# Linear attention, log attention and two routed expert feed-forward layers

A Trainium2 kernel in raw Bass, and a series of changes to it. Each change is traced through the code, then its result is given.

The kernel runs four sublayers over eight sequences of 512 tokens held in SBUF: linear attention, routed experts, log attention, and routed experts again. Each engine has its own instruction stream with a loop over batches, and the streams are pipelined: step b of the linear attention projects k and v of batch b while it finishes batch b - 1. PSUM banks have fixed roles in the linear attention: 0 and 1 hold the q products, 2 and 3 the k products, 4 holds v, 5 and 6 the sums, the numerators and, in 5, the output products, and 7 the transposes. Only semaphores order the engines. `signals` starts most counts in this phase at one batch's worth, as if a batch 0 had passed, so a wait such as `a_prod` at `4 * b` has the same form in every step.

## The inputs

The reference program's inputs, by name, type and shape:

~~~text
L0_attn_a_x: float32 [8, 512, 128]
L0_attn_a_W_qkv: float32 [128, 384]
L0_attn_a_W_out: float32 [128, 128]
L0_attn_b_w_qkv: float32 [384, 128]
L0_attn_b_w_ky: float32 [128, 128]
L0_attn_b_w_proj: float32 [128, 128]
L0_ffn_sg_w: float32 [256, 128]
L0_ffn_su_w: float32 [256, 128]
L0_ffn_sd_w: float32 [128, 256]
L0_ffn_router_w: float32 [8, 128]
L0_ffn_routing_bias: float32 [8]
L0_ffn_wg: float32 [8, 256, 128]
L0_ffn_wu: float32 [8, 256, 128]
L0_ffn_wd: float32 [8, 128, 256]
~~~

## The kernel

This version passes the check below. Parts that the changes do not touch are left out, as marked.

~~~python
from contextlib import ExitStack
import numpy as np
import concourse.bass as bass
from concourse import mybir
F32 = mybir.dt.float32
F32R = mybir.dt.float32r
ALU = mybir.AluOpType
ACT = mybir.ActivationFunctionType
AX = mybir.AxisListType
B, T, D = 8, 512, 128
H, HD = 16, 8
TT = T // 128
E, INNER = 9, 256
IC = INNER // 128
ROUTED = E - 1
SCALE = HD ** -0.5
LN_EPS = 1e-5
EPS = 1e-6
CLIP_LO, CLIP_HI = float(np.exp(np.float32(-15.0))), float(np.exp(np.float32(15.0)))
ROPE_BASE = 500000.0
GROUPS = H // 4
PARTS = 4
HALF = H // 2
OW = HALF * HD + HALF
OT = 2 * OW
def shape_constants():
# ... lines 27 to 30 left out
    cos = np.tile(np.cos(emb), (1, H)).astype(np.float32)
    sin = np.tile(np.sin(emb) * sign, (1, H)).astype(np.float32)
    tables = {
        "rope_q": np.stack([cos.T * np.float32(SCALE), sin.T * np.float32(SCALE)], 1),
        "rope_k": np.stack([cos.reshape(TT, 128, D), sin.reshape(TT, 128, D)], 0)
        .transpose(2, 0, 1, 3),
# ... lines 37 to 42 left out
    tables["minus_low"] = np.tile(np.repeat(-rows, HD, axis=0), (4, 1))
    tables["choice_rank"] = np.tile(np.arange(ROUTED, 0, -1, dtype=np.float32), (128, TT))
    return {k: np.ascontiguousarray(v, dtype=np.float32).reshape(v.shape[0], -1) for k, v in tables.items()}
CONSTANTS = {"rope_q": 2 * T, "rope_k": 2 * TT * D, "identity": 128, "same_head": D, "head_mask": H,
             "minus_low": 2,
             "choice_rank": TT * ROUTED}
WEIGHTS = {"w_qk_rot": 2 * D, "w_qkv": 3 * D, "w_out": D, "b_q": GROUPS * 128, "b_ky": GROUPS * 128,
# ... lines 50 to 52 left out
def build(nc, x_in, ins, out):
    ctx = ExitStack()
    with ctx:
        def sb(name, shape, dtype=F32):
            return ctx.enter_context(nc.sbuf_tensor(name, shape, dtype))
        def sem(name):
            return ctx.enter_context(nc.semaphore(name))
        psum = ctx.enter_context(nc.psum_tensor("psum", [128, 8, 512], F32))
        def bank(n, width=512):
            return psum[:, n, 0:width]
# ... lines 63 to 73 left out
        def xs(n, t=0, tiles=1):
            return x_res[:, bass.ds((n - 1) * (TT * D) + t * D, tiles * D)]
        starts = {engine: [] for engine in ("tensor", "vector", "scalar", "pool")}
        def signals(engine, prefix, passed=1.0, **steps):
            made = [(sem(f"{prefix}_{name}"), k) for name, k in steps.items()]
            starts[engine] += [(s, int(k * passed)) for s, k in made if int(k * passed)]
            return [s for s, _ in made]
        def start(eng, engine):
            for s, k in starts[engine]:
                eng.sem_inc(s, k)
# ... lines 84 to 98 left out
        dram_r = nc.dram_tensor("r_scratch", (H, 128), F32, kind="Internal").ap()
        loaded_x0, loaded_x, loaded_first, loaded = (sem(k) for k in ("loaded_x0", "loaded_x", "loaded_first", "loaded"))
        setup = sem("setup")
        SETUP = 4 + 2 * TT
        first_loads = ["identity", "w_qkv", "w_qk_rot", "rope_q", "rope_k", "same_head", "w_out", "head_mask"]
        rest_loads = [k for k in [*const, *w] if k not in first_loads]
        class Norm:
            def __init__(self, name, used, used_count, used_before=0):
                self.used, self.used_count, self.used_before = used, used_count, used_before
                self.stats_done, self.mean_done, self.var_ready, self.hat_ready = signals(
                    "vector", name, stats_done=TT, mean_done=TT, var_ready=1, hat_ready=TT)
                self.rstd_ready, = signals("pool", name, rstd_ready=1)
                self.turned, = signals("tensor", name, turned=1)
                self.xT_ready, = signals("scalar", name, xT_ready=1)
                self.go = sem(f"{name}_go")
            def vector_stats(self, v, n):
                for t in range(TT):
                    nc.vector.bn_stats(stats[:, t, :], xs(n, t)).then_inc(self.stats_done, 1)
                v.wait_ge(self.stats_done, n * TT + TT)
                v.wait_ge(self.hat_ready, n * TT)
                v.sem_inc(self.go, 1)
                for t in range(TT):
                    nc.vector.bn_aggr(mean_var[:, t, :], stats[:, t, :]).then_inc(self.mean_done, 1)
                v.wait_ge(self.mean_done, n * TT + TT)
                nc.vector.tensor_scalar(var_eps[:], mean_var[:, :, 1], LN_EPS, None, ALU.add).then_inc(self.var_ready, 1)
            def pool_rstd(self, p, n):
                p.wait_ge(self.var_ready, n + 1)
                nc.gpsimd.tensor_tensor(rstd[:], var_eps[:], neg_half[:], ALU.pow).then_inc(self.rstd_ready, 1)
            def vector_hat(self, v, n):
                v.wait_ge(self.rstd_ready, n + 1)
                v.wait_ge(self.turned, n)
                for t in range(TT):
                    nc.vector.tensor_scalar(x_hat[:, t, :], xs(n, t), mean_var[:, t, 0:1], rstd[:, t:t + 1],
                                            ALU.subtract, ALU.mult).then_inc(self.hat_ready, 1)
            def tensor_turn(self, pe, n, to):
                pe.wait_ge(self.hat_ready, n * TT + TT)
                pe.wait_ge(self.xT_ready, n)
                for t in range(TT):
                    mm = nc.tensor.transpose(bank(to)[:, t * 128:(t + 1) * 128], x_hat[:, t, :], ident[:])
                mm.then_inc(self.turned, 1)
            def scalar_copy(self, a, n, frm):
                a.wait_ge(self.turned, n + 1)
                a.wait_ge(self.used, n * self.used_count - self.used_before)
                nc.scalar.copy(xT[:], bank(frm)).then_inc(self.xT_ready, 1)
        def num_den(first_bank):
            return psum[:, first_bank:first_bank + 2, :].rearrange("p b (t n) -> p (b t) n", t=2)
        def after(eng, previous):
            if previous:
                x_done, count, norm = previous
                eng.wait_ge(x_done, count)
                eng.wait_ge(norm.xT_ready, B + 2)
        a_q, a_kv, a_sum, a_num, a_oT, a_y = signals("tensor", "a", q=1, kv=1, sum=1, num=1, oT=1, y=1)
        a_prod, a_rope, a_min, a_feat, a_bd, a_den, a_rec, a_o, a_x = signals(
            "vector", "a", prod=4, rope=2, min=2, feat=2, bd=2, den=1, rec=1, o=1, x=1)
        a_exp, a_v, a_oTc = signals("scalar", "a", exp=2, v=1, oTc=1)
        na = Norm("a", a_kv, 1)
        q_prod = ring_a[:, 0:2 * T].rearrange("p (a n) -> p a n", a=2)
        k_prod = ring_a[:, 2 * T:4 * T].rearrange("p (a n) -> p a n", a=2)
        q_exp, k_exp = ring_a[:, 4 * T:5 * T], ring_a[:, 5 * T:6 * T]
        q_feat, k_feat = ring_a[:, 6 * T:7 * T], ring_a[:, 7 * T:8 * T]
        v_ones = r_rows[:, 0, 0:TT * (D + 1)].rearrange("p (t n) -> p t n", t=TT)
        rope_q = ring_b[:, 0:2 * T].rearrange("p (a n) -> p a n", a=2)
        rope_k = ring_b[:, 2 * T:2 * T + 2 * TT * D].rearrange("p (a n) -> p a n", a=2)
        tiles = lambda ap: ap.rearrange("p (t n) -> p t n", t=TT)
        def a_sums(pe, b):
            pe.wait_ge(a_feat, 2 * b)
            pe.wait_ge(a_v, b)
            for t in range(TT):
                mm = nc.tensor.matmul(bank(5, D + 1), tiles(k_feat)[:, t, :], v_ones[:, t, :],
                                      start=t == 0, stop=t == TT - 1)
            mm.then_inc(a_sum, 1)
        def a_numerators(pe, b):
            pe.wait_ge(a_bd, 2 * b)
            for t in range(TT):
                mm = nc.tensor.matmul(num_den(5)[:, t, 0:D + H], tiles(q_feat)[:, t, :], kv_bd[:],
                                      start=True, stop=True)
            mm.then_inc(a_num, 1)
        def a_output(pe, b):
            pe.wait_ge(a_o, b)
            pe.wait_ge(na.xT_ready, b + 1)
            for t in range(TT):
                mm = nc.tensor.transpose(tiles(bank(7))[:, t, :], o_tok[:, t, :], ident[:])
            mm.then_inc(a_oT, 1)
            pe.wait_ge(a_oTc, b)
            for t in range(TT):
                mm = nc.tensor.matmul(tiles(bank(5))[:, t, :], oT[:, t * 128:(t + 1) * 128], w["w_out"][:],
                                      start=True, stop=True)
            mm.then_inc(a_y, 1)
        def a_project_q(pe, n):
            pe.wait_ge(na.xT_ready, n + 1)
            pe.wait_ge(a_prod, 4 * n - 2)
            nc.tensor.matmul(bank(0), w["w_qkv"][:, 0:D], xT[:], start=True, stop=True)
            nc.tensor.matmul(bank(1), w["w_qk_rot"][:, 0:D], xT[:], start=True, stop=True).then_inc(a_q, 1)
        def a_tensor_step(pe, b, ending=True):
            if ending:
                pe.wait_ge(a_x, b - 1)
                a_sums(pe, b)
            pe.wait_ge(a_prod, 4 * b)
            pe.wait_ge(a_v, b)
            for n, weight in ((2, w["w_qkv"][:, D:2 * D]), (3, w["w_qk_rot"][:, D:2 * D]), (4, w["w_qkv"][:, 2 * D:3 * D])):
                for t in range(TT):
                    mm = nc.tensor.matmul(tiles(bank(n))[:, t, :], xT[:, t * 128:(t + 1) * 128], weight,
                                          start=True, stop=True)
            mm.then_inc(a_kv, 1)
            if ending:
                a_numerators(pe, b)
                pe.wait_ge(a_oTc, b - 1)
            na.tensor_turn(pe, b + 1, 7)
            a_project_q(pe, b + 1)
            if ending:
                a_output(pe, b)
        def attn_a_tensor(pe):
            na.tensor_turn(pe, 1, 7)
            a_project_q(pe, 1)
            a_tensor_step(pe, 1, ending=False)
            with pe.Fori(2, B + 1) as b:
                a_tensor_step(pe, b)
            pe.wait_ge(a_x, B)
            a_sums(pe, B + 1)
            a_numerators(pe, B + 1)
            a_output(pe, B + 1)
        def a_keep_heads(v, b):
            v.wait_ge(a_sum, b)
            v.wait_ge(a_num, b - 1)
            nc.vector.tensor_tensor(kv_bd[:, 0:D], bank(5, D), const["same_head"][:], ALU.mult).then_inc(a_bd, 1)
            nc.vector.tensor_scalar(kv_bd[:, D:D + H], const["head_mask"][:], psum[:, 5, D:D + 1], None,
                                    ALU.mult).then_inc(a_bd, 1)
        def a_divide(v, b):
            v.wait_ge(a_num, b)
            nc.vector.tensor_scalar(den[:], num_den(5)[:, :, D:D + H], EPS, None, ALU.max).then_inc(a_den, 1)
            v.wait_ge(a_den, b)
            nc.vector.reciprocal(rec[:], den[:]).then_inc(a_rec, 1)
            v.wait_ge(a_rec, b)
            v.wait_ge(a_oT, b - 1)
            nc.vector.tensor_tensor(o_tok[:].rearrange("p t (h d) -> p t h d", d=HD),
                                    num_den(5)[:, :, 0:D].rearrange("p t (h d) -> p t h d", d=HD),
                                    rec[:].unsqueeze(3).broadcast_to([128, TT, H, HD]),
                                    ALU.mult).then_inc(a_o, 1)
        def a_add(v, b):
            v.wait_ge(a_y, b)
            nc.vector.tensor_tensor(xs(b - 1, 0, TT), bank(5), xs(b - 1, 0, TT), ALU.add).then_inc(a_x, 1)
        def a_rotate(v, b, n, prod, first_bank, table):
            v.wait_ge(a_feat, 2 * b + n - 1)
            for m in range(2):
                nc.vector.tensor_tensor(prod[:, m, :], bank(first_bank + m), table[:, m, :], ALU.mult).then_inc(a_prod, 1)
            v.wait_ge(a_prod, 4 * b + 2 * n + 2)
            nc.vector.tensor_tensor(prod[:, 0, :], prod[:, 0, :], prod[:, 1, :], ALU.add).then_inc(a_rope, 1)
            v.wait_ge(a_rope, 2 * b + n + 1)
            nc.vector.tensor_scalar((q_exp, k_exp)[n], prod[:, 0, :], 0.0, None, ALU.min).then_inc(a_min, 1)
        def a_feature(v, b, n, prod, e, feat):
            v.wait_ge(a_exp, 2 * b + n + 1)
            v.wait_ge((a_num, a_sum)[n], b)
            nc.vector.scalar_tensor_tensor(feat, prod[:, 0, :], 0.0, e, ALU.max, ALU.add).then_inc(a_feat, 1)
        def a_rotate_q(v, n):
            v.wait_ge(a_q, n + 1)
            a_rotate(v, n, 0, q_prod, 0, rope_q)
        def a_vector_step(v, b, ending=True):
            if ending:
                a_keep_heads(v, b)
            na.vector_stats(v, b + 1)
            v.wait_ge(a_kv, b + 1)
            a_rotate(v, b, 1, k_prod, 2, rope_k)
            na.vector_hat(v, b + 1)
            if ending:
                a_divide(v, b)
            a_feature(v, b, 0, q_prod, q_exp, q_feat)
            a_feature(v, b, 1, k_prod, k_exp, k_feat)
            a_rotate_q(v, b + 1)
            if ending:
                a_add(v, b)
        def attn_a_vector(v):
            na.vector_stats(v, 1)
            na.vector_hat(v, 1)
            a_rotate_q(v, 1)
            a_vector_step(v, 1, ending=False)
            with v.Fori(2, B + 1) as b:
                a_vector_step(v, b)
            a_keep_heads(v, B + 1)
            a_divide(v, B + 1)
            a_add(v, B + 1)
        def a_copy_output(a, b):
            a.wait_ge(a_oT, b)
            a.wait_ge(a_y, b - 1)
            nc.scalar.copy(oT[:], bank(7)).then_inc(a_oTc, 1)
        def a_exponential(a, b, n):
            a.wait_ge(a_min, 2 * b + n + 1)
            e = (q_exp, k_exp)[n]
            nc.scalar.activation(e, e, ACT.Exp).then_inc(a_exp, 1)
        def a_scalar_step(a, b, ending=True):
            a.wait_ge(a_kv, b + 1)
            a.wait_ge(a_sum, b)
            nc.scalar.copy(v_ones[:, :, 0:D], tiles(bank(4))).then_inc(a_v, 1)
            a_exponential(a, b, 1)
            na.scalar_copy(a, b + 1, 7)
            if ending:
                a_copy_output(a, b)
            a_exponential(a, b + 1, 0)
        def attn_a_scalar(a):
            na.scalar_copy(a, 1, 7)
            a_exponential(a, 1, 0)
            a_scalar_step(a, 1, ending=False)
            with a.Fori(2, B + 1) as b:
                a_scalar_step(a, b)
            a_copy_output(a, B + 1)
        def attn_a_pool(p):
            na.pool_rstd(p, 1)
            with p.Fori(1, B + 1) as b:
                na.pool_rstd(p, b + 1)
        silu_out = ring_a[:, 0:IC * T].rearrange("p (c n) -> p c n", c=IC)
        hidden = ring_a[:, IC * T:3 * IC * T].rearrange("p (e c n) -> p e c n", e=2, c=IC)
        w_parts = stacks[:, 0:4 * E * INNER].rearrange("p (g a e c n) -> p g a e c n", g=2, a=2, e=E, c=IC)
        w_whole = [w[k][:].rearrange("p (e c n) -> p e c n", e=E, c=IC) for k in ("w_gate", "w_up")]
        PRODUCTS = ((0, 0), (0, 1), (1, 0))
        w_down = w["w_down"][:].rearrange("p (e c n) -> p e c n", e=E, c=IC)
        by_expert = lambda ap: ap.rearrange("p (t e) -> p t e", e=ROUTED)
        spread = lambda ap: ap.unsqueeze(2).broadcast_to([128, TT, ROUTED])
        EC = E * IC
        XC = 1 + ROUTED * TT
        LINKS = 17
        class Experts:
            def __init__(self, name, previous):
                self.previous = previous
                self.logits, self.gate_up, self.y = signals("tensor", name, logits=1, gate_up=EC, y=E)
                self.logit_ready, self.chain, self.weight_ready, self.hidden, self.x = signals(
                    "vector", name, logit_ready=1, chain=LINKS, weight_ready=1, hidden=EC, x=XC)
                self.exp_ready, self.silu, self.x_high = signals("scalar", name, exp_ready=1, silu=EC, x_high=1)
                self.x_low, = signals("vector", name, x_low=1)
                self.w_high, self.w_low = signals("scalar", name, passed=0, w_high=1)[0], signals(
                    "vector", name, passed=0, w_low=1)[0]
                self.norm = Norm(name, self.logits, 1)
                self.done = (self.x, (B + 1) * XC, self.norm)
            def tensor_turn(self, pe, n):
                pe.wait_ge(self.x_low, n)
                self.norm.tensor_turn(pe, n, 6)
            def tensor(self, pe):
# ... lines 334 to 336 left out
                with pe.Fori(1, B + 1) as b:
                    pe.wait_ge(self.norm.xT_ready, b + 1)
                    pe.wait_ge(self.logit_ready, b)
                    for t in range(TT):
                        mm = nc.tensor.matmul(psum[:, 7, t * ROUTED:(t + 1) * ROUTED], xT[:, t * 128:(t + 1) * 128],
                                              w["w_router"][:], start=True, stop=True)
                    mm.then_inc(self.logits, 1)
                    pe.wait_ge(self.x_high, b + 1)
# ... lines 345 to 366 left out
            def scalar_parts(self, a, n):
                self.norm.scalar_copy(a, n, 6)
                a.wait_ge(self.gate_up, n * EC)
                nc.scalar.copy(x_high, bank(6)).then_inc(self.x_high, 1)
            def scalar(self, a):
# ... lines 372 to 376 left out
                with a.Fori(1, B + 1) as b:
                    a.wait_ge(self.logit_ready, b + 1)
                    nc.scalar.activation(route[:, 0], logit[:], ACT.Exp, scale=-1.0).then_inc(self.exp_ready, 1)
                    for e in range(E):
                        for c in range(IC):
# ... lines 382 to 385 left out
            def pool(self, p):
                after(p, self.previous)
                self.norm.pool_rstd(p, 1)
                with p.Fori(1, B + 1) as b:
                    self.norm.pool_rstd(p, b + 1)
# ... lines 391 to 431 left out
            def vector_parts(self, v, n):
                v.wait_ge(self.x_high, n + 1)
                nc.vector.tensor_tensor(x_low, bank(6), x_high.bitcast(F32), ALU.subtract).then_inc(self.x_low, 1)
            def vector(self, v):
                after(v, self.previous)
                self.norm.vector_stats(v, 1)
                self.norm.vector_hat(v, 1)
                for e in range(E):
# ... lines 440 to 444 left out
                with v.Fori(1, B + 1) as b:
# ... lines 446 to 448 left out
                                            ALU.add).then_inc(self.logit_ready, 1)
                    for e in range(E + 1):
                        if e < E:
                            for c in range(IC):
                                v.wait_ge(self.silu, b * EC + e * IC + c + 1)
                                if c == 0:
                                    v.wait_ge(self.y, b * E + max(e - 1, 0))
                                nc.vector.tensor_tensor(hidden[:, e % 2, c, :], bank(2 + c), silu_out[:, c, :],
                                                        ALU.mult).then_inc(self.hidden, 1)
                                if e < 2:
                                    n = e * IC + c
                                    self.routing(v, b, range((LINKS + 1) * n // 4, (LINKS + 1) * (n + 1) // 4))
                        if e == 4:
                            self.norm.vector_stats(v, b + 1)
                        if e == 6:
                            self.norm.vector_hat(v, b + 1)
                        if e > 0:
                            v.wait_ge(self.y, b * E + e)
                            y = tiles(bank(4 + (e - 1) % 2))
                            if e == 1:
                                nc.vector.tensor_tensor(xs(b, 0, TT), bank(4), xs(b, 0, TT), ALU.add).then_inc(self.x, 1)
                                v.wait_ge(self.weight_ready, b + 1)
                                continue
                            v.wait_ge(self.x, b * XC + 1 + (e - 2) * TT)
                            for t in range(TT):
                                nc.vector.scalar_tensor_tensor(xs(b, t), y[:, t, :], gate_weight[:, t, e - 2:e - 1],
                                                               xs(b, t), ALU.mult, ALU.add).then_inc(self.x, 1)
                        if e == E - 1:
                            self.vector_parts(v, b + 1)
        UNITS = [(k, k) for k in range(TT)] + [(k, q) for k in range(TT) for q in range(k + 1, TT)]
        NA, NB = 2 * TT, len(UNITS) // 2
        KA, KB = NA * GROUPS, NB * GROUPS
        TICKS = "B0 A0 A1 B1 A2 A3 B2 A4 A5 B3 A6 B4 A7".split()
        NT = len(TICKS)
        assert [t for t in TICKS if t[0] == "A"] == [f"A{i}" for i in range(NA)]
        A_STEPS = [(2, 0), (1, 0), (2, 1), (1, 1), (3, 0), (0, 0), (3, 1), (0, 1)]
        BUILD = {0: 0, 7: 1, 10: 2}
        HALVES = {1: (-1, 3, 0), 2: (-1, 3, 1), 3: (-1, 4, 0), 4: (-1, 4, 1), 5: (0, 0, 0), 6: (0, 0, 1), 8: (0, 1, 0), 9: (0, 1, 1), 11: (0, 2, 0), 12: (0, 2, 1)}
        STACKED = {1: 0, 7: 1, 10: 2}
        LOGS = {2: 0, 5: 1, 8: 2, 11: 3}
        POOL_STEPS = "A0 B0 A1 A2 B1 A3 Q0 A4 Q1 A5 Q2 A6 Q3 A7".split()
        TURN_R = (7, 3, 3, 3)
        LAG = 2
        POOL_FROM = 1
        RING = 4
        head_q = stacks[:, 0:H * T].rearrange("p (h n) -> p h n", h=H)
        stack_ky = stacks[:, H * T:(H + 2) * T].rearrange("p (g n) -> p g n", g=2)
        stack_k = stacks[:, (H + 2) * T:].rearrange("p (g n) -> p g n", g=GROUPS)
        high, stack_q = x_high, x_low
        exps = ring_a[:].rearrange("p (r a n) -> p r a n", r=RING, a=2)
        ring = ring_b[:].rearrange("p (r n) -> p r n", r=RING)
        half_sums = sb("half_sums", [OW, 2, T])
        exp_sums, exp_sums_eps, r_tok = (sb(k, [128, TT, 4]) for k in ("exp_sums", "exp_sums_eps", "r_tok"))
        r_rowsT = sb("r_rowsT", [TT * 4, 128])
        def zero_stacks(eng, engine, heads, zeroed):
            engine.memset(head_q[:, heads[0]:heads[1], :].bitcast(F32), 0.0).then_inc(zeroed, 1)
        class LogAttention:
            def __init__(self, previous):
                self.previous = previous
                (self.v_product, self.b_score, self.sum_b, self.num, self.oT, self.y) = signals(
                    "tensor", "b", v_product=1, b_score=KB, sum_b=KB, num=2, oT=1, y=1)
                self.a_score, = signals("tensor", "b", passed=1 / 2, a_score=KA)
                self.r_turned, = signals("tensor", "b", passed=3 / 4, r_turned=4)
                self.stack_product, = signals("tensor", "b", passed=1 / 4, stack_product=3 * GROUPS)
                (self.v_ready, self.ratio, self.den, self.rec, self.o, self.x) = signals(
                    "vector", "b", v_ready=2, ratio=KB, den=2, rec=2, o=2, x=1)
                self.clip, self.exp_sum = signals("vector", "b", passed=1 / 2, clip=KA, exp_sum=KA)
                self.sum_eps, self.r_ready = signals("vector", "b", passed=3 / 4, sum_eps=4, r_ready=4)
                self.stack, self.head_q = signals("vector", "b", passed=1 / 4, stack=3 * GROUPS, head_q=POOL_FROM * GROUPS)
                self.head_q_pool, = signals("pool", "b", passed=1 / 4, head_q_pool=(4 - POOL_FROM) * GROUPS)
                self.abs, self.ln, self.half_ready, self.oTc = signals(
                    "scalar", "b", abs=KB, ln=KB, half_ready=2, oTc=1)
                self.exp, = signals("scalar", "b", passed=1 / 2, exp=KA)
                self.r_copied, = signals("scalar", "b", passed=3 / 4, r_copied=4)
# ... lines 523 to 530 left out
            def spreads(self, b, s):
                return 16 * (4 * (b - 1) + s + 2)
            def build_product(self, pe, b, s, piece):
                if (s, piece) == (2, 1):
                    pe.wait_ge(self.x, b)
                if (s, piece) == (1, 0):
                    pe.wait_ge(self.norm.xT_ready, b + 2)
                pe.wait_ge(self.stack, b * 3 * GROUPS + 3 * s + piece)
                g = (s + 3) % GROUPS
                weight = w[("b_q", "b_ky", "b_k")[piece]]
                nc.tensor.matmul(bank(4), weight[:, g * 128:(g + 1) * 128], xT[:], start=True,
                                 stop=True).then_inc(self.stack_product, 1)
            def score(self, pe, b, s, t, alone=False):
                n = s * NT + t
# ... lines 545 to 558 left out
                if kind == "A":
                    g, (qb, pair) = (s + 2) % GROUPS, A_STEPS[i]
                    if i == 0:
                        pe.wait_ge(self.stack, b * 3 * GROUPS + 3 * s)
# ... lines 563 to 565 left out
                    for h in range(2):
                        mm = nc.tensor.matmul(bank(first + h, (qb + 1) * 128),
                                              head_q[:, 4 * g + 2 * pair + h, qb * 128:(qb + 1) * 128],
                                              stack_ky[:, (s + 1) % 2, 0:(qb + 1) * 128], start=True, stop=True)
                    mm.then_inc(self.a_score, 1)
                else:
                    for m, (kb, qb) in enumerate(UNITS[2 * i:2 * i + 2]):
                        mm = nc.tensor.matmul(bank(first + m), stack_k[:, s, kb * 128:(kb + 1) * 128],
                                              head_q[:, 4 * s:4 * s + 4, qb * 128:(qb + 1) * 128],
                                              start=True, stop=True)
                    mm.then_inc(self.b_score, 1)
            def weighted_values(self, pe, b, s, i, m):
# ... lines 578 to 587 left out
                for h in range(4):
                    mm = nc.tensor.matmul(psum[0:OW, 5 + s % GROUPS // 2, qb * 128:(qb + 1) * 128],
                                          values[:, kb, 4 * (s % GROUPS) + h, :],
                                          ring[:, (s * NB + i) % RING, m * T + h * 128:m * T + (h + 1) * 128],
                                          start=first and m == 0 and h == 0,
                                          stop=last and m == 1 and h == 3, skip_group_check=True)
                if m == 1:
                    mm.then_inc(self.sum_b, 1)
            def turn_r(self, pe, b, s):
                pe.wait_ge(self.r_ready, b * 4 + s + 1)
                pe.wait_ge(self.r_copied, b * 4 + s)
                if s == 0:
                    pe.wait_ge(self.v_ready, 2 * b + 2)
                if s == 1:
                    pe.wait_ge(self.norm.xT_ready, b + 2)
                if s == 2:
                    pe.wait_ge(self.oTc, b)
                nc.tensor.transpose(psum[0:TT * 4, 7, 0:128], r_tok[:].rearrange("p t h -> p (t h)"),
                                    ident[:]).then_inc(self.r_turned, 1)
            def turn_half(self, pe, b, half, chain=True):
                if half == 0:
                    pe.wait_ge(self.half_ready, 2 * b)
                    pe.wait_ge(self.r_copied, 4 * b + (2 if chain else 0))
                else:
                    pe.wait_ge(self.o, 2 * b - 1)
                for t in range(TT):
                    mm = nc.tensor.transpose(bank(7)[:, t * OW:(t + 1) * OW], half_sums[:, half, t * 128:(t + 1) * 128],
                                             ident[0:OW, 0:OW])
                mm.then_inc(self.num, 1)
            def turn_output(self, pe, b):
                pe.wait_ge(self.o, 2 * b)
                for t in range(TT):
                    mm = nc.tensor.transpose(tiles(bank(7))[:, t, :], o_tok[:, t, :], ident[:])
                mm.then_inc(self.oT, 1)
            def project(self, pe, b, pieces):
                pe.wait_ge(self.oTc, b)
                pe.wait_ge(self.stack, b * 3 * GROUPS + pieces)
                for t in range(TT):
                    mm = nc.tensor.matmul(tiles(bank(4))[:, t, :], oT[:, t * 128:(t + 1) * 128], w["b_proj"][:],
                                          start=True, stop=True)
                mm.then_inc(self.y, 1)
            def tensor_slot(self, pe, b, s, stage_b=True, stage_a=True, chain=True, ending=True):
                for t, tick in enumerate(TICKS):
                    if (stage_a if tick[0] == "A" else stage_b):
# ... lines 632 to 649 left out
                    if ending and s == 2 and t == 3:
                        self.project(pe, b, 2 * 3 + 1)
            def tensor_batch(self, pe, b, ending=True):
                pe.wait_ge(self.r_copied, b * 4)
                for t in range(TT):
                    mm = nc.tensor.matmul(tiles(bank(7))[:, t, :], xT[:, t * 128:(t + 1) * 128],
                                          w["b_v"][:], start=True, stop=True)
                mm.then_inc(self.v_product, 1)
                for s in range(GROUPS):
                    self.tensor_slot(pe, b, s, ending=ending)
# ... lines 660 to 675 left out
            def logarithm(self, a, b, s, i):
                a.wait_ge(self.ratio, b * KB + s * NB + i + 1)
                r = ring[:, (s * NB + i) % RING, :]
                nc.scalar.activation(r, r, ACT.Ln, bias=1.0).then_inc(self.ln, 1)
            def scalar_slot(self, a, b, s, stage_b=True, stage_a=True, chain=True, ending=True):
                for t, tick in enumerate(TICKS):
                    kind, i = tick[0], int(tick[1])
                    first = 2 * ((s * NT + t) % 2)
                    if kind == "A" and stage_a:
                        a.wait_ge(self.a_score, b * KA + s * NA + i + 1)
                        a.wait_ge(self.exp_sum, b * KA + s * NA + i + 1 - RING)
                        width = (A_STEPS[i][0] + 1) * 128
                        nc.scalar.activation(exps[:, i % RING, :, 0:width], psum[:, first:first + 2, 0:width],
                                             ACT.Exp, scale=SCALE).then_inc(self.exp, 1)
                    if kind == "B" and stage_b:
                        step = s * NB + i
# ... lines 692 to 717 left out
            def copy_half(self, a, b, half):
                a.wait_ge(self.sum_b, b * KB + (half + 1) * KB // 2)
                a.wait_ge(self.num, 2 * b)
                nc.scalar.copy(half_sums[:, half, :], psum[0:OW, 5 + half, :]).then_inc(self.half_ready, 1)
            def copy_output(self, a, b):
                a.wait_ge(self.oT, b)
                a.wait_ge(self.y, b - 1)
                nc.scalar.copy(oT[:], bank(7)).then_inc(self.oTc, 1)
# ... lines 726 to 759 left out
            def sum_exps(self, v, b, s, i):
                qb, pair = A_STEPS[i]
                v.wait_ge(self.mask_a, b * KA + s * NA + i + 1)
                nc.vector.tensor_reduce(exp_sums[:, qb, 2 * pair:2 * pair + 2],
                                        exps[:, i % RING, :, 0:(qb + 1) * 128], AX.X, ALU.add).then_inc(self.exp_sum, 1)
            def copy_values(self, v, b, half):
                for t in range(TT):
                    dst = diagonal(values[:, t, half * HALF:(half + 1) * HALF, :].rearrange("p h n -> p (h n)"))
                    ins = nc.vector.tensor_copy(dst, psum[:, 7, t * D + half * HALF * HD:t * D + (half + 1) * HALF * HD]
                                                .rearrange("p (h d) -> p h d", d=HD))
                ins.then_inc(self.v_ready, 1)
# ... lines 771 to 786 left out
            def add_output(self, v, b):
                v.wait_ge(self.y, b)
                nc.vector.tensor_tensor(xs(b - 1, 0, TT), bank(4), xs(b - 1, 0, TT), ALU.add).then_inc(self.x, 1)
            def vector_slot(self, v, b, s, stage_b=True, stage_a=True, chain=True, ending=True):
                if chain:
                    for i in range(NA - LAG, NA):
# ... lines 793 to 798 left out
                for t, tick in enumerate(TICKS):
                    kind, i = tick[0], int(tick[1])
                    if kind == "A" and stage_a:
                        e = exps[:, i % RING, :, 0:(A_STEPS[i][0] + 1) * 128]
                        v.wait_ge(self.exp, b * KA + s * NA + i + 1)
                        nc.vector.tensor_scalar(e, e, CLIP_HI, CLIP_LO, ALU.min, ALU.max).then_inc(self.clip, 1)
                        if i >= LAG:
                            self.sum_exps(v, b, s, i - LAG)
                    if kind == "B" and stage_b:
# ... lines 808 to 815 left out
                        ins.then_inc(self.ratio, 1)
                    if t in STACKED:
                        self.build_stack(v, b, s, STACKED[t])
                    if not stage_b:
                        continue
                    if t == 2 and s == 0:
                        self.norm.vector_stats(v, b + 1)
                    if t == 6 and s == 0:
                        self.norm.vector_hat(v, b + 1)
# ... lines 825 to 831 left out
            def vector(self, v):
                after(v, self.previous)
                self.norm.vector_stats(v, 1)
                self.norm.vector_hat(v, 1)
                zero_stacks(v, nc.vector, (H // 2, H), self.zeroed_vector)
# ... lines 837 to 847 left out
                self.add_output(v, B + 1)
            def vector_batch(self, v, b, ending=True):
                v.wait_ge(self.v_product, b + 1)
                v.wait_ge(self.sum_b, b * KB - NB)
                self.copy_values(v, b, 0)
                for s in range(GROUPS):
                    self.vector_slot(v, b, s, ending=ending)
            def copy_q(self, p, b, s, j):
                if j == POOL_FROM:
                    p.wait_ge(self.stack, b * 3 * GROUPS + 3 * s + 1)
                    p.sem_inc(self.go, 1)
                    p.wait_ge(self.b_score, b * KB + s * NB)
                    p.sem_inc(self.go, 1)
                rows = slice(32 * j, 32 * (j + 1))
                nc.gpsimd.tensor_copy(head_q[rows, 4 * ((s + 3) % GROUPS) + j, :], stack_q[rows, :].bitcast(F32)
                                      ).then_inc(self.head_q_pool, 1)
            def pool_slot(self, p, b, s, stage_b=True, stage_a=True):
                before, last_a, last_q = None, None, None
                for tick in POOL_STEPS:
# ... lines 867 to 886 left out
                    if kind == "A" and stage_a:
                        p.wait_ge(self.clip, b * KA + s * NA + i + 1)
                        p.sem_inc(self.go, 1)
                        qb = A_STEPS[i][0]
                        e = exps[:, i % RING, :, qb * 128:(qb + 1) * 128]
                        nc.gpsimd.affine_select(out=e, in_=e, pattern=[[0, 2], [-1, 128]], compare_op=ALU.is_ge,
# ... lines 893 to 901 left out
            def pool(self, p):
                after(p, self.previous)
                self.norm.pool_rstd(p, 1)
                zero_stacks(p, nc.gpsimd, (0, H // 2), self.zeroed_pool)
                p.wait_ge(self.zeroed_pool, 1)
                p.wait_ge(self.zeroed_vector, 1)
                self.pool_slot(p, 0, 1, stage_b=False, stage_a=False)
                self.pool_slot(p, 0, 2, stage_b=False)
                self.pool_slot(p, 0, 3, stage_b=False)
                with p.Fori(1, B + 1) as b:
                    for s in range(GROUPS):
                        self.pool_slot(p, b, s)
# ... lines 914 to 927 left out
            def sync(self, sp):
                after(sp, self.previous)
                self.spread_r(sp, 0, 3, first=True)
                with sp.Fori(1, B + 1) as b:
                    for s in range(GROUPS):
                        self.spread_r(sp, b, s)
                sp.wait_ge(self.spread, 16 * (4 * B + 1))
        def diagonal(ap):
            return bass.AP(ap.tensor, ap.offset, [ap.ap[0], [OW + HD, HALF], [1, HD]])
        ffn_1 = Experts("f1", (a_x, B + 1, na))
        log_attn = LogAttention(ffn_1.done)
        ffn_2 = Experts("f2", log_attn.done)
# ... lines 940 to 942 left out
        def _(s):
            def load(name, signal):
                dst = {"rope_q": ring_b[:, 0:2 * T], "rope_k": ring_b[:, 2 * T:2 * T + 2 * TT * D]}.get(name)
                if dst is None:
                    dst = (const[name] if name in const else w[name])[:]
                s.dma_start(dst, ins[name]).then_inc(signal, 16)
# ... lines 949 to 984 left out
        def _(v):
            start(v, "vector")
            v.wait_ge(setup, SETUP)
            v.wait_ge(loaded_x0, 16)
            v.wait_ge(loaded_first, 16 * len(first_loads))
            v.wait_ge(loaded_x, 16 * (B - 1))
            attn_a_vector(v)
            v.wait_ge(loaded, 16 * len(rest_loads))
            ffn_1.vector(v)
            log_attn.vector(v)
            ffn_2.vector(v)
        @block.scalar
        def _(a):
            start(a, "scalar")
            a.wait_ge(setup, SETUP)
            attn_a_scalar(a)
            a.wait_ge(loaded, 16 * len(rest_loads))
            ffn_1.scalar(a)
            log_attn.scalar(a)
            ffn_2.scalar(a)
        @block.tensor
        def _(pe):
            start(pe, "tensor")
            pe.wait_ge(setup, SETUP)
            pe.wait_ge(loaded_first, 16 * len(first_loads))
            attn_a_tensor(pe)
            pe.wait_ge(loaded, 16 * len(rest_loads))
            ffn_1.tensor(pe)
            log_attn.tensor(pe)
            ffn_2.tensor(pe)
def lay_out(inputs):
    w_qkv = inputs["L0_attn_a_W_qkv"]
    turned = np.arange(D).reshape(H, 2, HD // 2)[:, ::-1].reshape(-1)
    stacked = np.tile(np.arange(D).reshape(H, 1, HD), (1, PARTS, 1)).reshape(-1)
    def with_shared(shared, routed):
        return np.concatenate([shared[None], routed], 0)
# ... lines 1021 to 1023 left out
    laid = {
# ... lines 1025 to 1036 left out
        "router_bias": np.tile(inputs["L0_ffn_routing_bias"], (128, TT)),
    }
    return {k: np.ascontiguousarray(v) for k, v in laid.items()}
def kernel(**inputs):
    from concourse import bacc
    from concourse.bass_utils import run_bass_kernel_spmd
    inputs = {k: np.asarray(v) for k, v in inputs.items()}
    arrays = {"x": np.ascontiguousarray(inputs["L0_attn_a_x"].reshape(B * T, D)), **shape_constants(), **lay_out(inputs)}
    nc = bacc.Bacc("TRN2", target_bir_lowering=False, num_devices=1)
    dram = {k: nc.dram_tensor(f"in_{k}", a.shape, mybir.dt.from_np(a.dtype), kind="ExternalInput").ap()
            for k, a in arrays.items()}
    out = nc.dram_tensor("out", (B * T, D), F32, kind="ExternalOutput").ap()
    build(nc, dram["x"], dram, out)
    result = run_bass_kernel_spmd(nc, [{f"in_{k}": a for k, a in arrays.items()}], core_ids=[0])
    return result.results[0]["out"].reshape(B, T, D)
~~~

## The check

Each version is built for the chip and then run in the instruction-level simulator with its race detector on. The run must end, and the outputs must be finite and agree with the reference within bounds. A version can fail by a data race (a PSUM bank conflict among them), a semaphore race, a deadlock, NaN or inf, wrong values, a read of memory that it has not written, or a refusal by the build. The simulator fills memory that was never written with NaN and refuses most reads of bytes that still belong to an earlier tile.

## Change 1, to the kernel above

~~~diff
--- before.py
+++ after.py
@@ -184,16 +184,14 @@
                 mm = nc.tensor.matmul(tiles(bank(5))[:, t, :], oT[:, t * 128:(t + 1) * 128], w["w_out"][:],
                                       start=True, stop=True)
             mm.then_inc(a_y, 1)
-        def a_project_q(pe, n):
-            pe.wait_ge(na.xT_ready, n + 1)
-            pe.wait_ge(a_prod, 4 * n - 2)
+        def a_tensor_step(pe, b, ending=True):
+            pe.wait_ge(na.xT_ready, b + 1)
+            pe.wait_ge(a_prod, 4 * b)
             nc.tensor.matmul(bank(0), w["w_qkv"][:, 0:D], xT[:], start=True, stop=True)
             nc.tensor.matmul(bank(1), w["w_qk_rot"][:, 0:D], xT[:], start=True, stop=True).then_inc(a_q, 1)
-        def a_tensor_step(pe, b, ending=True):
             if ending:
                 pe.wait_ge(a_x, b - 1)
                 a_sums(pe, b)
-            pe.wait_ge(a_prod, 4 * b)
             pe.wait_ge(a_v, b)
             for n, weight in ((2, w["w_qkv"][:, D:2 * D]), (3, w["w_qk_rot"][:, D:2 * D]), (4, w["w_qkv"][:, 2 * D:3 * D])):
                 for t in range(TT):
@@ -204,12 +202,11 @@
                 a_numerators(pe, b)
                 pe.wait_ge(a_oTc, b - 1)
             na.tensor_turn(pe, b + 1, 7)
-            a_project_q(pe, b + 1)
             if ending:
+                pe.wait_ge(na.xT_ready, b + 2)
                 a_output(pe, b)
         def attn_a_tensor(pe):
             na.tensor_turn(pe, 1, 7)
-            a_project_q(pe, 1)
             a_tensor_step(pe, 1, ending=False)
             with pe.Fori(2, B + 1) as b:
                 a_tensor_step(pe, b)
@@ -249,13 +246,12 @@
             v.wait_ge(a_exp, 2 * b + n + 1)
             v.wait_ge((a_num, a_sum)[n], b)
             nc.vector.scalar_tensor_tensor(feat, prod[:, 0, :], 0.0, e, ALU.max, ALU.add).then_inc(a_feat, 1)
-        def a_rotate_q(v, n):
-            v.wait_ge(a_q, n + 1)
-            a_rotate(v, n, 0, q_prod, 0, rope_q)
         def a_vector_step(v, b, ending=True):
+            v.wait_ge(a_q, b + 1)
+            a_rotate(v, b, 0, q_prod, 0, rope_q)
+            na.vector_stats(v, b + 1)
             if ending:
                 a_keep_heads(v, b)
-            na.vector_stats(v, b + 1)
             v.wait_ge(a_kv, b + 1)
             a_rotate(v, b, 1, k_prod, 2, rope_k)
             na.vector_hat(v, b + 1)
@@ -263,13 +259,11 @@
                 a_divide(v, b)
             a_feature(v, b, 0, q_prod, q_exp, q_feat)
             a_feature(v, b, 1, k_prod, k_exp, k_feat)
-            a_rotate_q(v, b + 1)
             if ending:
                 a_add(v, b)
         def attn_a_vector(v):
             na.vector_stats(v, 1)
             na.vector_hat(v, 1)
-            a_rotate_q(v, 1)
             a_vector_step(v, 1, ending=False)
             with v.Fori(2, B + 1) as b:
                 a_vector_step(v, b)
@@ -280,22 +274,21 @@
             a.wait_ge(a_oT, b)
             a.wait_ge(a_y, b - 1)
             nc.scalar.copy(oT[:], bank(7)).then_inc(a_oTc, 1)
-        def a_exponential(a, b, n):
-            a.wait_ge(a_min, 2 * b + n + 1)
-            e = (q_exp, k_exp)[n]
-            nc.scalar.activation(e, e, ACT.Exp).then_inc(a_exp, 1)
         def a_scalar_step(a, b, ending=True):
+            def exponential(n):
+                a.wait_ge(a_min, 2 * b + n + 1)
+                e = (q_exp, k_exp)[n]
+                nc.scalar.activation(e, e, ACT.Exp).then_inc(a_exp, 1)
+            exponential(0)
             a.wait_ge(a_kv, b + 1)
             a.wait_ge(a_sum, b)
             nc.scalar.copy(v_ones[:, :, 0:D], tiles(bank(4))).then_inc(a_v, 1)
-            a_exponential(a, b, 1)
+            exponential(1)
             na.scalar_copy(a, b + 1, 7)
             if ending:
                 a_copy_output(a, b)
-            a_exponential(a, b + 1, 0)
         def attn_a_scalar(a):
             na.scalar_copy(a, 1, 7)
-            a_exponential(a, 1, 0)
             a_scalar_step(a, 1, ending=False)
             with a.Fori(2, B + 1) as b:
                 a_scalar_step(a, b)
@@ -481,10 +474,10 @@
         TICKS = "B0 A0 A1 B1 A2 A3 B2 A4 A5 B3 A6 B4 A7".split()
         NT = len(TICKS)
         assert [t for t in TICKS if t[0] == "A"] == [f"A{i}" for i in range(NA)]
-        A_STEPS = [(2, 0), (1, 0), (2, 1), (1, 1), (3, 0), (0, 0), (3, 1), (0, 1)]
+        A_STEPS = [(3, 0), (0, 0), (3, 1), (0, 1), (2, 0), (1, 0), (2, 1), (1, 1)]
         BUILD = {0: 0, 7: 1, 10: 2}
         HALVES = {1: (-1, 3, 0), 2: (-1, 3, 1), 3: (-1, 4, 0), 4: (-1, 4, 1), 5: (0, 0, 0), 6: (0, 0, 1), 8: (0, 1, 0), 9: (0, 1, 1), 11: (0, 2, 0), 12: (0, 2, 1)}
-        STACKED = {1: 0, 7: 1, 10: 2}
+        STACKED = {1: 0, 8: 1, 11: 2}
         LOGS = {2: 0, 5: 1, 8: 2, 11: 3}
         POOL_STEPS = "A0 B0 A1 A2 B1 A3 Q0 A4 Q1 A5 Q2 A6 Q3 A7".split()
         TURN_R = (7, 3, 3, 3)
~~~

The change moves the q projection, its rotation and its exponential to the start of each step's tensor, vector and scalar streams, and alters `A_STEPS` and `STACKED`. Two things are to be checked: whether the waits on `a_prod` and `a_q` order writes and reads of banks 0 and 1 without a cycle, and whether `a_output` writes bank 7 only after `scalar_copy` has read it.

`a_prod` starts at 4 and each batch adds four. Step b writes banks 0 and 1 after `pe.wait_ge(a_prod, 4 * b)`, the count at which batch b - 1 has read banks 0 to 3, so the k matmuls are covered too. The reader waits with `v.wait_ge(a_q, b + 1)`. That increment sits on the bank 1 matmul, and the Trainium skill's TensorE page says matmuls complete in program order, which covers bank 0. Count 4b needs `a_kv` at b, raised in tensor step b - 1. `exponential(0)` needs `a_min` at 2b + 1, raised by the q rotation before any k work. No circle forms.

`na.tensor_turn(pe, b + 1, 7)` writes bank 7, and `scalar_copy` reads it and raises `xT_ready` to b + 2. `pe.wait_ge(na.xT_ready, b + 2)` stands ahead of `a_output`. The copy itself needs `turned` and `a_kv`, both raised by earlier tensor work, and the `a_min` counts awaited ahead of it need nothing from `a_output(pe, b)`.

`A_STEPS` still lists each of its eight pairs once. `STACKED` keeps pieces 0, 1, 2 in order, and `build_product` waits on `stack` by piece, not tick. Piece 1 at tick 8 comes after A5, whose score precedes the product at `BUILD` tick 10.

Verdict: it passes the check.

Result: the version passed the check.

## Change 2, to the kernel above

~~~diff
--- before.py
+++ after.py
@@ -204,12 +204,11 @@
                 a_numerators(pe, b)
                 pe.wait_ge(a_oTc, b - 1)
             na.tensor_turn(pe, b + 1, 7)
-            a_project_q(pe, b + 1)
             if ending:
+                pe.wait_ge(na.xT_ready, b + 2)
                 a_output(pe, b)
         def attn_a_tensor(pe):
             na.tensor_turn(pe, 1, 7)
-            a_project_q(pe, 1)
             a_tensor_step(pe, 1, ending=False)
             with pe.Fori(2, B + 1) as b:
                 a_tensor_step(pe, b)
~~~

The change removes both calls of `a_project_q` from the tensor stream and puts a wait on `na.xT_ready` ahead of `a_output`. Two things are to be checked: whether every `a_q` count that `a_rotate_q` waits for is reached by some increment, and whether `a_output` transposes into bank 7 only after `scalar_copy` has read that bank into `xT`.

`a_q` starts at 1, and its increment stands in `a_project_q`, which now has no call. `a_rotate_q(v, 1)` waits for 2, so the vector stream stops there for good: one fault. For bank 7, `pe.wait_ge(na.xT_ready, b + 2)` follows `na.tensor_turn(pe, b + 1, 7)`, and `scalar_copy` raises that count only once it has read the bank. That place holds.

A third place breaks earlier. `na.tensor_turn(pe, 1, 7)` waits for `xT_ready` at 1, its start value. `a_tensor_step(pe, 1, ending=False)` then waits for `a_prod` at 4 and `a_v` at 1, again start values. The k matmuls reading `xT[:, t * 128:(t + 1) * 128]` therefore follow the transposes with nothing to hold them.

`scalar_copy(a, 1, 7)`, which fills `xT` for batch 1, starts only when the last transpose has raised `turned` to 2, and it then copies 512 columns. The wait for `xT_ready` at 2 went with `a_project_q(pe, 1)`. The matmul reads `xT` before its first fill, and this is met before the stalled vector wait, which shows only after every engine has stopped.

Verdict: it reads memory that it has not written, or goes out of bounds.

Result: the version read memory that it had not written, or went out of bounds.

~~~text
RuntimeError: Attempt to read data for sbuf tensor xT (id: 31) accessed memory that's uninitialized
~~~

## Change 3, on top of change 1

~~~diff
--- before.py
+++ after.py
@@ -184,14 +184,16 @@
                 mm = nc.tensor.matmul(tiles(bank(5))[:, t, :], oT[:, t * 128:(t + 1) * 128], w["w_out"][:],
                                       start=True, stop=True)
             mm.then_inc(a_y, 1)
-        def a_tensor_step(pe, b, ending=True):
-            pe.wait_ge(na.xT_ready, b + 1)
-            pe.wait_ge(a_prod, 4 * b)
+        def a_project_q(pe, n):
+            pe.wait_ge(na.xT_ready, n + 1)
+            pe.wait_ge(a_prod, 4 * n - 2)
             nc.tensor.matmul(bank(0), w["w_qkv"][:, 0:D], xT[:], start=True, stop=True)
             nc.tensor.matmul(bank(1), w["w_qk_rot"][:, 0:D], xT[:], start=True, stop=True).then_inc(a_q, 1)
+        def a_tensor_step(pe, b, ending=True):
             if ending:
                 pe.wait_ge(a_x, b - 1)
                 a_sums(pe, b)
+            pe.wait_ge(a_prod, 4 * b)
             pe.wait_ge(a_v, b)
             for n, weight in ((2, w["w_qkv"][:, D:2 * D]), (3, w["w_qk_rot"][:, D:2 * D]), (4, w["w_qkv"][:, 2 * D:3 * D])):
                 for t in range(TT):
@@ -202,11 +204,12 @@
                 a_numerators(pe, b)
                 pe.wait_ge(a_oTc, b - 1)
             na.tensor_turn(pe, b + 1, 7)
+            a_project_q(pe, b + 1)
             if ending:
-                pe.wait_ge(na.xT_ready, b + 2)
                 a_output(pe, b)
         def attn_a_tensor(pe):
             na.tensor_turn(pe, 1, 7)
+            a_project_q(pe, 1)
             a_tensor_step(pe, 1, ending=False)
             with pe.Fori(2, B + 1) as b:
                 a_tensor_step(pe, b)
@@ -474,10 +477,10 @@
         TICKS = "B0 A0 A1 B1 A2 A3 B2 A4 A5 B3 A6 B4 A7".split()
         NT = len(TICKS)
         assert [t for t in TICKS if t[0] == "A"] == [f"A{i}" for i in range(NA)]
-        A_STEPS = [(3, 0), (0, 0), (3, 1), (0, 1), (2, 0), (1, 0), (2, 1), (1, 1)]
+        A_STEPS = [(2, 0), (1, 0), (2, 1), (1, 1), (3, 0), (0, 0), (3, 1), (0, 1)]
         BUILD = {0: 0, 7: 1, 10: 2}
         HALVES = {1: (-1, 3, 0), 2: (-1, 3, 1), 3: (-1, 4, 0), 4: (-1, 4, 1), 5: (0, 0, 0), 6: (0, 0, 1), 8: (0, 1, 0), 9: (0, 1, 1), 11: (0, 2, 0), 12: (0, 2, 1)}
-        STACKED = {1: 0, 8: 1, 11: 2}
+        STACKED = {1: 0, 7: 1, 10: 2}
         LOGS = {2: 0, 5: 1, 8: 2, 11: 3}
         POOL_STEPS = "A0 B0 A1 A2 B1 A3 Q0 A4 Q1 A5 Q2 A6 Q3 A7".split()
         TURN_R = (7, 3, 3, 3)
~~~

The change puts the q projection back into `a_project_q`, issued one step ahead on the tensor engine, and sets `A_STEPS` and `STACKED` to their earlier values. Two things are to be checked: whether `a_prod` at `4 * n - 2` means that `a_rotate` has read banks 0 and 1, and whether the wait in `a_project_q` keeps `a_output` off bank 7 until `scalar_copy` has read it.

`a_prod` starts at 4. In each vector step the q products come first and the k products second, so batch n - 1 takes the count to 4n - 2 with q and to 4n with k. The k products cannot be counted early, because `a_rotate` waits for 4n - 2 after its q products. The wait `4 * n - 2` therefore means that banks 0 and 1 have been read. Those q products need `a_q` at n, raised by `a_project_q` one step earlier, so the count is reachable. Banks 2 and 3 keep `pe.wait_ge(a_prod, 4 * b)`.

`a_project_q(pe, b + 1)` stands between `na.tensor_turn(pe, b + 1, 7)` and `a_output(pe, b)` and waits for `xT_ready` at b + 2, raised when `scalar_copy` has read bank 7. Ahead of that copy the scalar stream needs `a_min` up to 2b + 2, `a_kv` at b + 1 and `a_sum` at b, none of which depends on `a_output(pe, b)`.

`A_STEPS` lists each pair once. `STACKED` gives pieces 1 and 2 ticks 7 and 10, as `BUILD` does, and on `stack` each product waits only for earlier pieces.

Verdict: it passes the check.

Result: the version passed the check.

## Change 4, to the kernel above

~~~diff
--- before.py
+++ after.py
@@ -193,7 +193,6 @@
             if ending:
                 pe.wait_ge(a_x, b - 1)
                 a_sums(pe, b)
-            pe.wait_ge(a_prod, 4 * b)
             pe.wait_ge(a_v, b)
             for n, weight in ((2, w["w_qkv"][:, D:2 * D]), (3, w["w_qk_rot"][:, D:2 * D]), (4, w["w_qkv"][:, 2 * D:3 * D])):
                 for t in range(TT):
~~~

The change deletes the tensor engine's wait on `a_prod` ahead of the k and v projections in `a_tensor_step`. Two things are to be checked: whether the remaining waits order `a_rotate`'s reads of banks 2 and 3 before the matmuls that overwrite them, and whether `a_v` orders the scalar copy out of bank 4 before that bank is rewritten.

In `a_rotate`, the k products of batch b - 1 read banks 2 and 3 and take `a_prod` to 4(b - 1) + 4 = 4b. The vector stream waits for that count itself before it adds and takes the minimum, and `a_feature` comes after both. For b of 2 and more, `a_sums(pe, b)` stands ahead of the projections and waits for `a_feat` at 2b. `a_feat` starts at 2 and gains two per batch, so the increment to 2b belongs to the k feature of batch b - 1. The tensor engine passes it only after the vector engine has seen `a_prod` at 4b, so both reads are complete. Step 1 skips `a_sums`, but it makes this phase's first writes to these banks.

`a_v` starts at 1 and gains one per `nc.scalar.copy(v_ones[:, :, 0:D], tiles(bank(4)))`. The copy for batch b - 1 takes it to b. The Trainium skill's PSUM page says an increment attached to an engine instruction fires on its completion. `pe.wait_ge(a_v, b)` directly before the matmuls therefore keeps bank 4 until it has been read.

Verdict: it passes the check.

Result: the version passed the check.

## Change 5, to the kernel above

~~~diff
--- before.py
+++ after.py
@@ -253,9 +253,9 @@
             v.wait_ge(a_q, n + 1)
             a_rotate(v, n, 0, q_prod, 0, rope_q)
         def a_vector_step(v, b, ending=True):
+            na.vector_stats(v, b + 1)
             if ending:
                 a_keep_heads(v, b)
-            na.vector_stats(v, b + 1)
             v.wait_ge(a_kv, b + 1)
             a_rotate(v, b, 1, k_prod, 2, rope_k)
             na.vector_hat(v, b + 1)
@@ -290,9 +290,9 @@
             nc.scalar.copy(v_ones[:, :, 0:D], tiles(bank(4))).then_inc(a_v, 1)
             a_exponential(a, b, 1)
             na.scalar_copy(a, b + 1, 7)
+            a_exponential(a, b + 1, 0)
             if ending:
                 a_copy_output(a, b)
-            a_exponential(a, b + 1, 0)
         def attn_a_scalar(a):
             na.scalar_copy(a, 1, 7)
             a_exponential(a, 1, 0)
@@ -481,10 +481,10 @@
         TICKS = "B0 A0 A1 B1 A2 A3 B2 A4 A5 B3 A6 B4 A7".split()
         NT = len(TICKS)
         assert [t for t in TICKS if t[0] == "A"] == [f"A{i}" for i in range(NA)]
-        A_STEPS = [(2, 0), (1, 0), (2, 1), (1, 1), (3, 0), (0, 0), (3, 1), (0, 1)]
+        A_STEPS = [(3, 0), (0, 0), (3, 1), (0, 1), (2, 0), (1, 0), (2, 1), (1, 1)]
         BUILD = {0: 0, 7: 1, 10: 2}
         HALVES = {1: (-1, 3, 0), 2: (-1, 3, 1), 3: (-1, 4, 0), 4: (-1, 4, 1), 5: (0, 0, 0), 6: (0, 0, 1), 8: (0, 1, 0), 9: (0, 1, 1), 11: (0, 2, 0), 12: (0, 2, 1)}
-        STACKED = {1: 0, 7: 1, 10: 2}
+        STACKED = {1: 0, 8: 1, 11: 2}
         LOGS = {2: 0, 5: 1, 8: 2, 11: 3}
         POOL_STEPS = "A0 B0 A1 A2 B1 A3 Q0 A4 Q1 A5 Q2 A6 Q3 A7".split()
         TURN_R = (7, 3, 3, 3)
~~~

The change runs `vector_stats` before `a_keep_heads`, runs the next q exponential before `a_copy_output`, and alters `A_STEPS` and `STACKED`. Two things are to be checked: whether the `a_min` count for the next q can be reached before `a_copy_output` raises `a_oTc`, and whether `build_stack` at its new ticks reads bank 4 between the right writes of `build_product`.

`a_min` starts at 2 with two per batch, so `a_exponential(a, b + 1, 0)` awaits 2b + 3, raised by `a_rotate_q(v, b + 1)`. That needs `a_q` at b + 2, from `a_project_q(pe, b + 1)`, which the tensor engine issues before `a_output(pe, b)` and whose own waits are for `scalar_copy(a, b + 1, 7)` and older q products. On the vector engine `a_divide(v, b)` waits for `a_oT` at b - 1, and `a_add(v, b)`, which depends on `a_oTc` at b, comes after the rotation. The count is reached first. `vector_stats` ahead of `a_keep_heads` waits for hats of batch b and nothing from `a_sums`.

`build_product` waits for `stack` at 12b + 3s + piece before writing bank 4, so every earlier piece has been stacked. The vector engine still takes pieces 0, 1, 2 in order. Tick 8 awaits A5, whose score precedes `BUILD` tick 10. B4 at tick 11 follows the piece 2 product, which waits for pieces 0 and 1 only. No circle forms, and `A_STEPS` still holds each pair once.

Verdict: it passes the check.

Result: the version passed the check.

## Change 6, on top of change 5

~~~diff
--- before.py
+++ after.py
@@ -253,9 +253,9 @@
             v.wait_ge(a_q, n + 1)
             a_rotate(v, n, 0, q_prod, 0, rope_q)
         def a_vector_step(v, b, ending=True):
-            na.vector_stats(v, b + 1)
             if ending:
                 a_keep_heads(v, b)
+            na.vector_stats(v, b + 1)
             v.wait_ge(a_kv, b + 1)
             a_rotate(v, b, 1, k_prod, 2, rope_k)
             na.vector_hat(v, b + 1)
@@ -269,7 +269,6 @@
         def attn_a_vector(v):
             na.vector_stats(v, 1)
             na.vector_hat(v, 1)
-            a_rotate_q(v, 1)
             a_vector_step(v, 1, ending=False)
             with v.Fori(2, B + 1) as b:
                 a_vector_step(v, b)
@@ -290,9 +289,9 @@
             nc.scalar.copy(v_ones[:, :, 0:D], tiles(bank(4))).then_inc(a_v, 1)
             a_exponential(a, b, 1)
             na.scalar_copy(a, b + 1, 7)
-            a_exponential(a, b + 1, 0)
             if ending:
                 a_copy_output(a, b)
+            a_exponential(a, b + 1, 0)
         def attn_a_scalar(a):
             na.scalar_copy(a, 1, 7)
             a_exponential(a, 1, 0)
~~~

The change restores the earlier order of `vector_stats` and `a_keep_heads` and of `a_exponential` and `a_copy_output`, and removes `a_rotate_q(v, 1)` from the vector prologue. Two things are to be checked: whether the `a_prod` count that `a_rotate` awaits in the first `a_vector_step` can be reached, and whether the `a_min` count awaited by `a_exponential(a, 1, 0)` follows a write of `q_exp`.

`a_prod` starts at 4, and only the products in `a_rotate` add to it, one each. With the prologue call gone, the first rotation the vector stream meets is `a_rotate(v, b, 1, k_prod, 2, rope_k)` in step 1. Its two products take the count to 6. It then waits for `4 * b + 2 * n + 2`, which is 4 + 2 + 2 = 8. The next products come from `a_rotate_q(v, b + 1)`, later in the same stream, so the vector engine waits for its own later work.

`a_exponential(a, 1, 0)` waits for `a_min` at 3 from a start of 2. The next minimum stands behind the stuck wait, so the scalar engine parks. That minimum writes `k_exp`, so a count of 3 would not follow a write of `q_exp`: a second fault, never met because the vector engine stops first.

The circle spreads. `vector_hat(v, 2)` is behind the wait, `hat_ready` stays at 8, and `na.tensor_turn(pe, 2, 7)` needs 12. `var_ready` stays at 3 while `pool_rstd` for batch 3 needs 4. Every stream is blocked.

Verdict: it deadlocks.

Result: the version deadlocked.

~~~text
DeadlockException: Deadlock detected!
simulate(): machine quiescent with 9 timeline(s) still parked — deadlock:
  Core 0: DVE waits for an instruction of its own.
  The program has branches, so an instruction said to be still to come may never run.
  Core 0: DVE is stuck at I-819 (TensorTensor, kernel.py:245): a_prod (Sem111) is 6 and must be >= 8. DVE I-836 (TensorTensor, kernel.py:243) would add 1, but comes 12 instructions after this wait, on the same engine; 5 more instructions would add to it.
  Core 0: ACT is stuck at I-2763 (Activation, kernel.py:285): a_min (Sem113) is 2 and must be >= 3. DVE I-821 (TensorScalarPtr, kernel.py:247) would add 1, but comes 1 instruction after I-819, where DVE is stuck; 3 more instructions would add to it.
[cut]
~~~
